# A change to a kernel

A Trainium2 kernel in raw Bass. Each change is traced through the code before it is run; then its result is given, and at the end why.

## The inputs

From the reference program:

~~~python
kernel_name = 'mk_metaformer_d2_conv_nchw128_r4_e8d652'
~~~

The reference program's inputs, by name, type and shape:

~~~text
x: float32 [8, 32, 64, 64]
L0_conv_w1_real: float32 [32, 32, 32, 32]
L0_conv_w1_imag: float32 [32, 32, 32, 32]
L0_conv_w2_real: float32 [32, 32, 32, 32]
L0_conv_w2_imag: float32 [32, 32, 32, 32]
L0_ffn_gate_w: float32 [16, 32]
L0_ffn_gate_b: float32 [16]
L0_ffn_weight1: float32 [16, 33, 128]
L0_ffn_weight2: float32 [16, 129, 32]
L1_conv_w_d: float32 [32, 32, 9]
L1_conv_b_d: float32 [32]
L1_conv_w_u: float32 [32, 32, 9]
L1_conv_b_u: float32 [32]
L1_conv_w_r: float32 [32, 32, 9]
L1_conv_b_r: float32 [32]
L1_conv_w_l: float32 [32, 32, 9]
L1_conv_b_l: float32 [32]
L1_ffn_gate_w: float32 [16, 32]
L1_ffn_gate_b: float32 [16]
L1_ffn_weight1: float32 [16, 33, 128]
L1_ffn_weight2: float32 [16, 129, 32]
~~~

## The kernel

This version passes the check below. Parts that the changes do not touch are left out, as marked.

~~~python
from contextlib import ExitStack
import numpy as np
import concourse.bass as bass
from concourse import mybir
B, C, H, W = 8, 32, 64, 64
P = 128
BL, BH = P // C, B * C // P
TOK = H * W
KY = W // 2
NE, NHID = 16, 128
Q = 4
QRUN = 5
HO = H // Q
TAPS = 9
NT = TOK // P
BANK = 512
NW = 4
WRUN = W // NW
HB, MO = B // 2, P // 2
KYC = 4
NCH = KY // KYC
X8 = H // 2 // Q
WCOLS = 2 * X8 * KYC * 2 * C
NF = BH * TOK
LN_C_EPS, LN_T_EPS = (1e-6, 1e-6), 1e-5
MASKED = -3.0e38
F32 = mybir.dt.float32
BF16 = mybir.dt.bfloat16
ALU = mybir.AluOpType
ACT = mybir.ActivationFunctionType
AX_X = mybir.AxisListType.X
def build_kernel(nc, x_in, dft, wspec, conv_w, conv_b, gate_w, gate_b, w1, w2, b2, own, out):
    with ExitStack() as ctx:
        def sb(name, shape, dt=F32):
            return ctx.enter_context(nc.sbuf_tensor(name, shape, dt))
        def sem(name):
            return ctx.enter_context(nc.semaphore(name))
        RA, RB, RCD = sb("RA", [P, NF]), sb("RB", [P, NF]), sb("RCD", [P, 2 * NF])
        RC, RD = RCD[:, 0:NF], RCD[:, NF:2 * NF]
        RE = sb("RE", [P, 3 * WCOLS])
        PS = ctx.enter_context(nc.psum_tensor("PS", [P, 8, BANK], F32))
        dft_sb = sb("dft_sb", [P, 6, P])
        centre, ident, fwd_w, fwd_h, inv_h, inv_w = (dft_sb[:, i, :] for i in range(6))
# ... lines 44 to 51 left out
        eps_sb = sb("eps_sb", [P, 2])
        sums, std, rstd = sb("sums", [P, 256]), sb("std", [P, 256]), sb("rstd", [P, 256])
        cand, top8 = sb("cand", [P, 4 * 8]), sb("top8", [P, 8])
        negmax, expsum, rsum = sb("negmax", [P, 1]), sb("expsum", [P, 1]), sb("rsum", [P, 1])
# ... lines 56 to 60 left out
        espread = sb("espread", [P, B, C])
        warm = sb("warm", [P, P], BF16)
        s_x = [sem(f"x_loaded{i}") for i in range(8)]
        s_dft, s_par = sem("dft_loaded"), sem("params_loaded")
        s_w1 = [sem(f"w1_loaded{i}") for i in range(2)]
        s_wc = [sem(f"wspec_loaded{i}") for i in range(3)]
        s_xr = sem("x_reloaded")
        s_set, s_zero = sem("memsets_done"), sem("xb_zeroed")
        s_gp, s_gpc = sem("gate_projected"), sem("gate_copied")
        s_cen, s_sq, s_sum = sem("ln_centred"), sem("squared"), sem("summed")
        s_xc, s_sqp = sem("centred_copied"), sem("squared_pool")
        s_std, s_rec, s_nrm = sem("std_ready"), sem("rstd_ready"), sem("ln_normed")
        s_full, s_da, s_dd = sem("group_full"), sem("group_drained_act"), sem("group_drained_dve")
        s_f2, s_xba, s_xbd = sem("spectrum_full"), sem("xb_written_act"), sem("xb_written_dve")
        s_mix, s_ma, s_md = sem("mixed"), sem("mix_drained_act"), sem("mix_drained_dve")
        s_t0, s_t1 = sem("products_re_turned"), sem("products_im_turned")
        s_tmp, s_comb = sem("products_im_copied"), sem("products_combined")
# ... lines 78 to 81 left out
        s_ld, s_pm = sem("logits_drained"), sem("top8_of_quarter")
        s_mx, s_nm, s_rep = sem("top8_found"), sem("negmax_ready"), sem("top8_replaced")
        s_exp, s_rs, s_msk = sem("exps_ready"), sem("rsum_ready"), sem("weights_masked")
        s_wt, s_wtd = sem("weights_turned"), sem("weights_scaled")
        s_rt, s_rr = sem("rsum_turned"), sem("rsum_row_copied")
        s_rb, s_rp = sem("rsum_spread"), sem("rsum_rep_copied")
        s_pl, s_pc = sem("pooled_full"), sem("pooled_copied")
# ... lines 89 to 92 left out
        s_ff, s_fd = sem("follower_full"), sem("follower_drained")
# ... lines 94 to 102 left out
        N_SET, N_PAR = 6, 6
        def blk(region, n):
            return region[:, n * P:(n + 1) * P]
        def banks(b0, nb):
            return PS[:, b0:b0 + nb, :].rearrange("p k c -> p (k c)")
        XB = RB[:, :].rearrange("p (s x z r q b) -> p s x z r q b", s=2, x=X8, z=2 * KYC, r=2, q=Q)
        Z = RCD[:, :].rearrange("p (c x w n) -> p c x w n", c=NCH, x=X8, w=2)
        V = RA[:, :].rearrange("p (c x a r n) -> p c x a r n", c=NCH, x=X8, a=2, r=2)
        V_of_b = RA[:, :].rearrange("p (c m b) -> p c m b", c=NCH, b=B)
        WR = RE[:, :].rearrange("p (s a x y n) -> p s a x y n", s=3, a=2, x=X8, y=KYC)
        imtmp = RE[:, 0:2 * 1024].rearrange("p (s n) -> p s n", s=2)
        square = RE[:, 2 * WCOLS:3 * WCOLS].rearrange("p (s n) -> p s n", s=2)
        LT = RD[:, 0:TOK].rearrange("p (t h n) -> p t h n", h=BH, t=NT)
        L = (RB[:, 0:TOK], RC[:, 0:TOK])
        L2, E = RD[:, 0:TOK], RD[:, TOK:2 * TOK]
        WTOK = RE[:, 0:WCOLS].rearrange("p (t n) -> p t n", t=NT)
        XW = RD.rearrange("p (i b o v) -> p i b o v", i=Q, b=B, o=HO)
        XV = RE[:, 0:NF].rearrange("p (j b o v) -> p j b o v", j=Q, b=B, o=HO)
        XF = RB[:, :].rearrange("p (v j b o) -> p (v j) b o", v=HO, j=Q, b=B)
        CO = RD.rearrange("p (k i w t o) -> p k i w t o", k=NW, i=Q, w=WRUN, t=BH)
# ... lines 123 to 128 left out
        def by_run(ap, k):
            return ap.rearrange("p (h w) -> p h w", w=W)[:, :, W - WRUN * (k + 1):W - WRUN * k]
        def run_rows(ap):
            return ap.rearrange("p (h w) -> p h w", w=WRUN)
        T1_GROUP, T1_BANK = (0, 1, 4, 5, 2, 3, 6, 7), (0, 2, 4, 6, 0, 2, 0, 2)
        T1_ON_ACT = (2, 4, 6)
        G_LT = (8, 12)
        LN0, EX0 = (0, 16), (8, 24)
        POOL_GROUPS = (1, 3, 5)
        LNS, EXS = (0, 13), (8, 21)
        def slot(j):
            return banks(2 * (j % 4), 2)
        def wait_rows_turned(eng, j):
            on_act = sum(i in T1_ON_ACT for i in range(j + 1))
            if j in T1_ON_ACT:
                eng.wait_ge(s_da, on_act)
            else:
                eng.wait_ge(s_dd, j + 1 - on_act)
        def turn_slot(g):
            return banks(2 * (g % 2), 2)
        def dft_slot(g):
            return banks(4 + 2 * (g % 2), 2)
        def f1_pairs(g, i):
            o = RC.rearrange("p (t k r h) -> p t k r h", t=BH, k=KY, r=2)[:, g // 4, :, :, 16 * (g % 4):16 * (g % 4) + 16]
            return [(o, i.rearrange("p (h r k) -> p k r h", r=2, k=KY))]
        def t1_pairs(j):
            g = T1_GROUP[j]
            return [(RA[:, 1024 * g:1024 * g + 1024].rearrange("p (n a c) -> p n a c", n=8, a=2),
                     banks(T1_BANK[j], 2).rearrange("p (a n c) -> p n a c", a=2, n=8))]
        def xb_pairs(c, first):
            pairs = []
            for bl in (first, first + 1):
                for q in range(Q):
                    i = PS[C * bl:C * bl + C, 2 * (c % 2):2 * (c % 2) + 2, :].rearrange(
                        "p h (z q r x) -> p q x z r h", q=Q, r=2, x=X8)
                    o = XB[C * q:C * q + C, c % 2, :, :, :, q].rearrange("p x z r (b h) -> p b x z r h", h=BH)
                    pairs.append((o[:, bl], i[:, q]))
            return pairs
        def z_bank(c, k):
            return RCD[:, 2048 * c + BANK * k:2048 * c + BANK * (k + 1)]
# ... lines 169 to 176 left out
        def if2_pairs(g):
            o = RD.rearrange("p (t h r k) -> p t r h k", t=BH, h=H, r=2)[:, g % 2, :, :, 8 * (g // 2):8 * (g // 2) + 8]
            return [(o, dft_slot(g).rearrange("p (k r h) -> p r h k", k=8, r=2))]
        def t3_pairs(g):
            return [(RB[:, 1024 * g:1024 * g + 1024].rearrange("p (n a c) -> p n a c", n=8, a=2),
                     turn_slot(g).rearrange("p (a n c) -> p n a c", a=2, n=8))]
        def xw_pairs(g, i):
            i = i.rearrange("p (b o i v) -> p i b o v", b=BL, o=4, i=Q)
            o = XW[:, :, :, 4 * (g % 4):4 * (g % 4) + 4, :].rearrange("p i (b t) o v -> p t i b o v", t=BH)
            return [(o[:, g // 4], i)]
        FED = (5, 9)
        def ln_slot(g):
            return banks(2 * (g % 4), 2)
# ... lines 190 to 194 left out
        def part(x, l, g):
            if l == 0:
                return x[:, 1024 * g:1024 * g + 1024]
            return by_run(x, g)
        CW = (E, RC[:, TOK:2 * TOK])
        def centred(l, g):
            return RB[:, 1024 * (7 - g):1024 * (8 - g)] if l else RA[:, 1024 * g:1024 * g + 1024]
        def row_count(s, t):
            return 127 * (s // 2) + 63 * (s % 2) + t + 1
        def half_count(s, t, h):
            return 2 * row_count(s, t) - 1 + h
        def state_slot(s, u):
            return (u + 3 * (s % 2)) % 4
        def conv_bank(u, h):
            return PS[:, 2 * h + u % 2, 0:HB * HO].rearrange("p (b v) -> p b v", b=HB)
# ... lines 210 to 218 left out
        SRC, DST = (XW, XW, XV, XF), (XW, XW, XF, XF)
        MOVED = (6, 4, 3, 2)
        LAST_O = HO - sum(MOVED)
        def on_pool(n, m):
            return m == 3 or (m == 2 and n % 2 == 0)
# ... lines 224 to 231 left out
        def move_last_row(copy, j, u):
            i = Q - 1 - u
            return copy(XV[C * i:C * i + C, j, :, 0, :], state[C * j:C * j + C, state_slot(1, u), :, 1:1 + HO])
        def move_rows(eng, n, mine, sems):
            o1 = HO - sum(MOVED[:n])
            o0 = o1 - MOVED[n]
            eng.wait_ge(s_arc, 63 + 63 - Q * o0)
            for j in range(Q):
                for i in range(Q):
                    if mine(j, i):
                        eng.dma_start(XV[C * i:C * i + C, j, :, o0:o1, :],
                                      XW[C * j:C * j + C, i, :, o0:o1, :]).then_inc(sems[j], 16)
        def move_columns(eng, v0, v1, mine, done):
            k = NW - 1 - v0 // (HO // NW)
            w0 = Q * v0 % WRUN
            eng.wait_ge(s_arc, 3 * 63 - Q * LAST_O + 63 - Q * v0)
            for i in range(Q):
                for bl in range(BL):
                    if mine(i, bl):
                        eng.dma_start(CO[C * bl:C * bl + C, k, i, w0:w0 + Q * (v1 - v0)],
                                      XF[C * i:C * i + C, Q * v0:Q * v1, BH * bl:BH * bl + BH, :]
                                      ).then_inc(done, 16)
        def add_conv(eng, k, bh, done):
            x2 = by_run(RC[:, TOK * bh:TOK * (bh + 1)], k).rearrange("p (o i) w -> p o i w", i=Q)
            eng.tensor_tensor(X3[:, k, bh], CO[:, k, :, :, bh].rearrange("p i w o -> p o i w"), x2,
                              ALU.add).then_inc(done, 1)
        block = ctx.enter_context(nc.Block())
        @block.sync
        def _(sp):
            for g in range(8):
                sp.dma_start(RA[:, 1024 * g:1024 * g + 1024], x_in[:, 1024 * g:1024 * g + 1024]).then_inc(s_x[g], 16)
            for c in range(2):
                sp.dma_start(RE[:, WCOLS * c:WCOLS * (c + 1)], wspec[c]).then_inc(s_wc[c], 16)
            for o, i in ((conv_sb, conv_w), (gate_sb, gate_w), (gateb_sb, gate_b),
                         (w2_sb, w2), (b2_sb, b2), (own_sb, own)):
                sp.dma_start(o[:], i).then_inc(s_par, 16)
            sp.dma_start(w1_sb[:], w1[0]).then_inc(s_w1[0], 16)
            for c in range(2, NCH):
                if c == 2:
                    sp.wait_ge(s_sum, 8)
                else:
                    sp.wait_ge(s_mix, 4 * (c - 2))
                sp.dma_start(RE[:, WCOLS * (c % 3):WCOLS * (c % 3 + 1)], wspec[c]).then_inc(s_wc[c % 3], 16)
            sp.wait_ge(s_t0, NCH)
            sp.wait_ge(s_t1, NCH)
            sp.dma_start(RC, x_in).then_inc(s_xr, 16)
            sp.wait_ge(s_bz, 1)
            for p in (0, 2 * C, 3 * C):
                sp.dma_start(brow[p:p + 1], conv_b).then_inc(s_brow, 16)
            sp.wait_ge(s_h, 1)
            sp.dma_start(w1_sb[:], w1[1]).then_inc(s_w1[1], 16)
            for n in range(len(MOVED)):
                move_rows(sp, n, lambda j, i: i < 2, s_ph)
            for k in range(3):
                move_columns(sp, 12 - 4 * k, 16 - 4 * k, lambda i, bl: True, s_co[k])
            move_columns(sp, 2, 4, lambda i, bl: True, s_co[3])
            move_columns(sp, 0, 2, lambda i, bl: not on_pool(i, bl), s_co[3])
            for i in range(2 * NW):
                halves = out.rearrange("p (k t a n) -> p k a t n", k=NW, t=BH, a=2)
                done = RA[:, :].rearrange("p (k t a n) -> p k a t n", k=NW, t=BH, a=2)
                sp.wait_ge(s_ad, 16 + 2 * (i + 1))
                sp.dma_start(halves[:, i // 2, i % 2], done[:, i // 2, i % 2]).then_inc(s_out, 16)
            sp.wait_ge(s_out, 16 * 2 * NW)
        @block.gpsimd
        def _(pool):
            pool.memset(RB[:, :], 0.0).then_inc(s_zero, 1)
            def squares(l):
                for g in POOL_GROUPS:
                    pool.wait_ge(s_xc, 8 * l + g + 1)
                    pool.wait_ge(s_sum, EX0[l] + g - 1)
                    xc = centred(l, g)
                    pool.tensor_tensor(square[:, 1, 0:1024], xc, xc, ALU.mult).then_inc(s_sqp, 1)
            def split_bias():
                pool.wait_ge(s_mix, 4 * 6)
                pool.memset(brow, 0.0).then_inc(s_bz, 1)
                pool.wait_ge(s_brow, 16 * 3)
                pool.tensor_copy(biasT[:, :, :], brow).then_inc(s_split, 1)
                pool.wait_ge(s_split, 1)
                pool.tensor_tensor(rest, brow, biasT[:, :, :], ALU.subtract).then_inc(s_split, 1)
                pool.wait_ge(s_split, 2)
                pool.tensor_copy(biasT[2 * C:P], rest[2 * C:P]).then_inc(s_split, 1)
                pool.wait_ge(s_split, 3)
                pool.tensor_tensor(brow[3 * C:P], rest[3 * C:P], biasT[3 * C:P], ALU.subtract).then_inc(s_split, 1)
                pool.wait_ge(s_split, 4)
                pool.tensor_copy(biasT[3 * C:P], brow[3 * C:P]).then_inc(s_split, 1)
            split_bias()
            squares(0)
            pool.memset(state, 0.0).then_inc(s_pad, 1)
            for n in range(len(MOVED)):
                move_rows(pool, n, lambda j, i: i >= 2, s_php)
            for k in range(NW - 1):
                pool.wait_ge(s_co[k], 16 * Q * BL)
                for bh in range(BH):
                    add_conv(pool, k, bh, s_x3)
            move_columns(pool, 0, 2, on_pool, s_cop)
            squares(1)
        @block.tensor
        def _(pe):
            def row_tiles(region, n, lhs, rhs):
                for a in range(2):
                    own = slice(MO * a, MO * (a + 1))
                    out = region[:, BANK * a + MO * n:BANK * a + MO * (n + 1)]
                    if rhs is None:
                        m = pe.transpose(out, lhs[own], ident[own, own])
                    else:
                        m = pe.matmul(out, lhs[own], rhs[own, own], start=True, stop=True)
                return m
# ... lines 339 to 345 left out
            def centre_group(ln, g):
                if ln == 0:
                    pe.wait_ge(s_x[g], 16)
                else:
                    pe.wait_ge(s_ad, 4 * g + 3 if g < 2 else 16)
                if g >= 4:
                    pe.wait_ge(s_fd, 8 * ln + g - 3)
                for n in range(8):
                    if ln == 0:
                        src = blk(RA, 8 * g + n)
                    else:
                        first = 1024 * g + BANK * (n // Q)
                        src = RC[:, first + n % Q:first + BANK:Q]
                    if ln == 0:
                        m = pe.matmul(blk(ln_slot(g), n), src, centre, start=True, stop=True)
                        continue
                    for a in range(2):
                        own = slice(MO * a, MO * (a + 1))
                        m = pe.matmul(blk(ln_slot(g), n)[own], src[:, own], centre, start=True, stop=True)
                m.then_inc(s_cen, 1)
            def keep_warm(bank, n):
                for _ in range(n):
                    pe.matmul(PS[:, bank, 0:P], warm[:, :], warm[:, :], start=True, stop=True)
            def norm_tokens(ln, follow):
                def follower(g):
                    pe.wait_ge(s_nrm, 8 * ln + g + 1)
                    follow(g).then_inc(s_ff, 1)
                if ln == 1:
                    follower(0)
                for g in range(2 * ln, 4):
                    centre_group(ln, g)
                for g in range(ln, 8):
                    if ln == 1 and g == 6:
                        pe.wait_ge(s_fd, 8 + 5)
                        keep_warm(0, 20)
                    follower(g)
                    if 1 <= g < 5:
                        centre_group(ln, g + 3)
            pe.wait_ge(s_set, N_SET)
            keep_warm(7, 42)
            pe.wait_ge(s_dft, 16)
            def dft_w(g):
                for n in range(8):
                    m = pe.matmul(blk(ln_slot(g), n), blk(RD, 8 * g + n), fwd_w, start=True, stop=True)
                return m
            norm_tokens(0, dft_w)
            def turn_rows_of_spectrum(j):
                for n in range(8):
                    m = row_tiles(banks(T1_BANK[j], 2), n, blk(RC, 8 * T1_GROUP[j] + n), None)
                m.then_inc(s_full, 1)
            pe.wait_ge(s_fd, 5)
            turn_rows_of_spectrum(0)
            pe.wait_ge(s_fd, 6)
            turn_rows_of_spectrum(1)
            pe.wait_ge(s_fd, 8)
            turn_rows_of_spectrum(2)
            turn_rows_of_spectrum(3)
            def project_gates():
                wait_rows_turned(pe, 3)
                pe.wait_ge(s_par, 16 * N_PAR)
                for l in range(2):
                    m = pe.matmul(PS[:, 6 + l, 0:BL * NE], centre, gate_sb[:, l, :], start=True, stop=True)
                m.then_inc(s_gp, 1)
            def spectrum(c):
                if c == 0:
                    wait_rows_turned(pe, 0)
                    keep_warm(0, 16)
                    wait_rows_turned(pe, 2)
                elif c == 1:
                    wait_rows_turned(pe, 1)
                elif c < 6:
                    wait_rows_turned(pe, c + 2)
# ... lines 418 to 425 left out
                                      start=True, stop=True)
                m.then_inc(s_f2, 1)
            def mix(c):
                pe.wait_ge(s_xbd, c + 1)
                pe.wait_ge(s_xba, c + 1)
                if c < 4:
                    turn_rows_of_spectrum(4 + c)
                pe.wait_ge(s_wc[c % 3], 16 * (c // 3 + 1))
                for k in range(4):
                    if c >= 1:
                        pe.wait_ge(s_md if k < 2 else s_ma, 2 * (c - 1) + k % 2 + 1)
                    elif k >= 2:
                        pe.wait_ge(s_gpc, 1)
                    for n in range(8):
                        x, y = divmod(8 * k + n, KYC)
                        for a in range(2):
                            o = PS[64 * a:64 * a + 64, 4 + k, :].rearrange("p (x w y o) -> p x y w o", x=2, w=2, y=KYC)
                            m = pe.matmul(o[:, x % 2, y],
                                          XB[:, c % 2, x, 2 * y + a].rearrange("p r q b -> p (r q b)"),
                                          WR[:, c % 3, a, x, y, :], start=True, stop=True)
                    m.then_inc(s_mix, 1)
# ... lines 447 to 467 left out
            def turn(g, ins):
                for n, lhs in enumerate(ins):
                    m = row_tiles(turn_slot(g), n, lhs, None)
                m.then_inc(s_tf, 1)
            def turn_spectrum(c):
                pe.wait_ge(s_comb, max(c + 1, NCH - 1))
                if c >= 2:
                    pe.wait_ge(s_td, c - 1)
                turn(c, [V_of_b[:, c, :, BH * bl + bh] for bh in range(BH) for bl in range(BL)])
            def dft_h(g):
                pe.wait_ge(s_td, 2 * (g // 2) + 2)
                if g >= 2:
                    pe.wait_ge(s_dr, g - 1)
                for n in range(8):
                    m = pe.matmul(blk(dft_slot(g), n), blk(RB, KY * (g % 2) + 8 * (g // 2) + n), inv_h,
                                  start=True, stop=True)
                m.then_inc(s_df, 1)
# ... lines 485 to 515 left out
            def experts(l):
# ... lines 517 to 555 left out
                                              start=(t == 0), stop=(t == NT - 1))
                    return m
                for g in range(4):
                    pe.wait_ge(s_msk, 4 * l + g + 1)
                    if g >= 2:
                        pe.wait_ge(s_wtd, 4 * l + g - 1)
                    for n in range(8):
# ... lines 563 to 637 left out
            experts(1)
        @block.scalar
        def _(act):
            act.dma_start(dft_sb[:], dft).then_inc(s_dft, 16)
            def root(n, first, width, eps):
                act.wait_ge(s_sum, n + 1)
                act.activation(std[:, first:first + width], sums[:, first:first + width], ACT.Sqrt, bias=eps,
                               scale=1.0 / C).then_inc(s_std, 1)
            def norm_tokens(ln, pairs):
                def drain_follower(g):
                    act.wait_ge(s_ff, 8 * ln + g + 1)
                    for o, i in pairs(g, ln_slot(g)):
                        m = act.copy(o, i)
                    m.then_inc(s_fd, 1)
                for g in range(8):
                    if ln == 0 and g == 4:
                        drain_follower(0)
                    if ln == 0 and g >= 4:
                        drain_follower(g - 3)
                    act.wait_ge(s_cen, 8 * ln + g + 1)
                    if LN0[ln] + g >= 2:
                        act.wait_ge(s_sum, LN0[ln] + g - 1)
                    act.activation(square[:, g % 2, 0:1024], ln_slot(g), ACT.Square).then_inc(s_sq, 1)
                    if ln == 1:
                        if g >= 2:
                            drain_follower(g - 2)
                        root(LN0[1] + g, 32 * g, 32, eps_sb[:, 0:1])
                    elif g >= 1:
                        root(LN0[0] + g - 1, 32 * (g - 1), 32, eps_sb[:, 0:1])
                if ln == 0:
                    root(LN0[0] + 7, 224, 32, eps_sb[:, 0:1])
                    drain_follower(5)
                for g in range(6, 8):
                    drain_follower(g)
            def drain(j, pairs):
                act.wait_ge(s_full, j + 1)
                for o, i in pairs(j):
                    m = act.copy(o, i)
                m.then_inc(s_da, 1)
            act.wait_ge(s_set, N_SET)
            norm_tokens(0, f1_pairs)
            drain(2, t1_pairs)
            def spread(c):
                act.wait_ge(s_f2, c + 1)
                if c == 0:
                    act.wait_ge(s_zero, 1)
                if c >= 2:
                    act.wait_ge(s_mix, 4 * (c - 1))
                for o, i in xb_pairs(c, 2):
                    m = act.copy(o, i)
                m.then_inc(s_xba, 1)
            spread(0)
            for c in range(NCH):
# ... lines 691 to 697 left out
            for c in range(NCH):
                act.wait_ge(s_t1, c + 1)
                if c >= 2:
                    act.wait_ge(s_comb, c - 1)
                act.copy(imtmp[:, c % 2, :], banks(4 * (c % 2) + 2, 2)).then_inc(s_tmp, 1)
            for first, pairs in ((0, t2_pairs), (8, t3_pairs)):
                for g in range(8):
                    act.wait_ge(s_tf, first + g + 1)
                    for o, i in pairs(g):
                        m = act.copy(o, i)
                    m.then_inc(s_td, 1)
            def experts(l):
                for g in range(8):
                    act.wait_ge(s_pr, 8 * l + g + 1)
                    xc = PS[:, 4 * (g % 2):4 * (g % 2) + 4, 0:384].rearrange("p k (j n) -> p k j n", j=2)[:, :, :, 0:P]
                    t0, bh = 8 * (g // 2), g % 2
                    raw = PS[:, 4 * (g % 2):4 * (g % 2) + 4, 0:384].rearrange("p k (j n) -> p k j n", j=2)[:, :, :, P:]
                    act.copy(LT[:, t0:t0 + 8, bh, :].rearrange("p (k j) n -> p k j n", j=2), raw)
                    if g not in POOL_GROUPS:
                        act.wait_ge(s_sum, EX0[l] + g - 1)
                        act.activation(square[:, g % 2, 0:1024].rearrange("p (k j n) -> p k j n", k=4, j=2), xc,
                                       ACT.Square).then_inc(s_sq, 1)
                    act.copy(centred(l, g).rearrange("p (k j n) -> p k j n", k=4, j=2), xc).then_inc(s_xc, 1)
                    if g >= 1:
                        root(EX0[l] + g - 1, 32 * (g - 1), 32, eps_sb[:, 1:2])
                root(EX0[l] + 7, 224, 32, eps_sb[:, 1:2])
                for j in range(G_LT[l], G_LT[l] + 4):
                    act.wait_ge(s_full, j + 1)
                    o, i = lt_pair(l, j)
                    act.activation(o, i, ACT.Identity, bias=gateb_sb[:, l:l + 1]).then_inc(s_ld, 1)
                act.wait_ge(s_nm, l + 1)
                act.activation(E, L[l], ACT.Exp, bias=negmax[:, :], accum_out=expsum[:, :]).then_inc(s_exp, 1)
                act.wait_ge(s_rt, l + 1)
                act.copy(rs_row[:, :], PS[0:1, 6, 0:P]).then_inc(s_rr, 1)
                act.wait_ge(s_rb, l + 1)
                act.copy(rs_rep[:, :], PS[0:C, 7, 0:P]).then_inc(s_rp, 1)
                act.wait_ge(s_h, l + 1)
                act.activation(hid[:, :, :].rearrange("p e b -> p (e b)"), PS[:, 6, 0:P], ACT.Gelu).then_inc(s_g, 1)
# ... lines 736 to 740 left out
                def fetch(s, q, u):
                    act.activation(rowb[:, u], row_at(SRC[s], s, q, u), ACT.Identity).then_inc(s_row, 1)
                def archive(q, u):
                    act.copy(row_at(DST[s], s, q, u), state[:, state_slot(s, u), :, 1:1 + HO]).then_inc(s_arc, 1)
# ... lines 745 to 748 left out
                def hand_over(u):
                    for j in range(1 if u == Q - 1 else 0, Q):
                        move_last_row(act.copy, j, u).then_inc(s_lm, 1)
# ... lines 752 to 755 left out
                def last(u):
                    act.wait_ge(s_st, half_count(s, H - Q + u, 1))
                    hand_over(u) if s == 1 else archive(HO - 1, u)
# ... lines 759 to 785 left out
        def _(dve):
# ... lines 787 to 792 left out
            def norm_tokens(ln):
                def total(g):
                    dve.wait_ge(s_sq, LNS[ln] + g + 1)
                    dve.tensor_reduce(sums[:, 32 * g:32 * g + 32],
                                      square[:, g % 2, 0:1024].rearrange("p (a c) -> p a c", c=C), AX_X,
                                      ALU.add).then_inc(s_sum, 1)
                def norm(g, between=None):
                    r = rstd[:, 32 * g:32 * g + 32]
                    dve.wait_ge(s_std, LN0[ln] + g + 1)
                    dve.reciprocal(r, std[:, 32 * g:32 * g + 32]).then_inc(s_rec, 1)
                    dve.wait_ge(s_rec, LN0[ln] + g + 1)
                    if ln == 0:
                        m = dve.tensor_tensor(RD[:, 1024 * g:1024 * g + 1024].rearrange("p (a c) -> p a c", c=C),
                                              ln_slot(g).rearrange("p (a c) -> p a c", c=C),
                                              r.unsqueeze(2).to_broadcast([P, 32, C]), ALU.mult)
                    else:
                        for hb in range(2):
                            if hb == 1 and between is not None:
                                total(between)
                            k = slice(BANK * hb, BANK * (hb + 1))
                            m = dve.tensor_tensor(
                                RA[:, 1024 * g:1024 * g + 1024][:, k].rearrange("p (b j c) -> p j b c", b=BL, j=Q),
                                ln_slot(g)[:, k].rearrange("p (j b c) -> p j b c", b=BL, j=Q),
                                r[:, 16 * hb:16 * hb + 16].rearrange("p (j b) -> p j b", b=BL).unsqueeze(3)
                                .to_broadcast([P, Q, BL, C]), ALU.mult)
                    m.then_inc(s_nrm, 1)
                def add_experts(first, last):
                    for k in range(first, last):
                        ch, bh = divmod(k, 2)
                        x2 = RC[:, TOK * bh + BANK * ch:TOK * bh + BANK * (ch + 1)]
                        dve.wait_ge(s_sc, k + 1)
                        dve.tensor_tensor(x2, PS[:, 4 + k % 4, :], x2, ALU.add).then_inc(s_ad, 1)
                if ln == 0:
                    total(0)
                    total(1)
                    norm(0)
                    total(2)
                    norm(1)
                    total(3)
                    norm(2)
                else:
                    add_experts(0, FED[0] + 1)
                    total(0)
                    add_experts(FED[0] + 1, FED[1] + 1)
                    norm(0)
                    total(1)
                    add_experts(FED[1] + 1, 16)
                    norm(1)
                    total(2)
                    for g in range(2, 8):
                        norm(g, g + 1 if g < 7 else None)
                for g in range(3, 8 if ln == 0 else 3):
                    if g < 7:
                        total(g + 1)
                    norm(g)
            def drain(j, pairs):
                dve.wait_ge(s_full, j + 1)
                for o, i in pairs(j):
                    m = dve.tensor_copy(o, i)
                m.then_inc(s_dd, 1)
            norm_tokens(0)
            for j in (0, 1, 3):
                drain(j, t1_pairs)
            def spread(c):
                dve.wait_ge(s_f2, c + 1)
                if c == 0:
                    dve.wait_ge(s_zero, 1)
                if c >= 2:
                    dve.wait_ge(s_mix, 4 * (c - 1))
                for o, i in xb_pairs(c, 0):
                    m = dve.tensor_copy(o, i)
                m.then_inc(s_xbd, 1)
            spread(0)
            dve.wait_ge(s_gp, 1)
            dve.tensor_copy(proj[:, :, P:], PS[:, 6:8, 0:BL * NE]).then_inc(s_gpc, 1)
            for c in range(NCH):
# ... lines 869 to 872 left out
                for k in (0, 1):
                    dve.wait_ge(s_mix, 4 * c + k + 1)
                    dve.tensor_copy(z_bank(c, k), PS[:, 4 + k, :]).then_inc(s_md, 1)
            dve.tensor_copy(proj[:, :, 0:P], centre.unsqueeze(1).to_broadcast([P, 2, P])).then_inc(s_gpc, 1)
            for c in range(NCH):
                dve.wait_ge(s_t0, c + 1)
                dve.wait_ge(s_tmp, c + 1)
                by_re = banks(4 * (c % 2), 2).rearrange("p (a x r n) -> p x a r n", x=X8, a=2, r=2)
                by_im = imtmp[:, c % 2, :].rearrange("p (a x r n) -> p x a r n", x=X8, a=2, r=2)
                dve.tensor_tensor(V[:, c, :, :, 0, :], by_re[:, :, :, 0, :], by_im[:, :, :, 1, :], ALU.subtract)
                dve.tensor_tensor(V[:, c, :, :, 1, :], by_re[:, :, :, 1, :], by_im[:, :, :, 0, :],
                                  ALU.add).then_inc(s_comb, 1)
            for g in range(8):
                dve.wait_ge(s_df, g + 1)
                for o, i in if2_pairs(g):
# ... lines 888 to 894 left out
            def experts(l):
# ... lines 896 to 930 left out
                dve.tensor_scalar(negmax[:, :], top8[:, 0:1], -1.0, None, ALU.mult).then_inc(s_nm, 1)
                dve.match_replace(L2, top8[:, :], L[l], MASKED).then_inc(s_rep, 1)
                dve.wait_ge(s_exp, l + 1)
                dve.reciprocal(rsum[:, :], expsum[:, :]).then_inc(s_rs, 1)
                dve.wait_ge(s_rep, l + 1)
                def mask(g):
                    left, exps = part(L2, l, g), part(E, l, g)
                    chosen = CW[l][:, 1024 * g:1024 * g + 1024]
                    dve.scalar_tensor_tensor(out=run_rows(chosen) if l else chosen, in0=left, scalar=MASKED / 2,
                                             in1=exps, op0=ALU.is_le, op1=ALU.mult).then_inc(s_msk, 1)
                def weigh(g):
                    dve.wait_ge(s_wt, 4 * l + g + 1)
                    dve.tensor_tensor(WTOK[:, 8 * g:8 * g + 8, :].rearrange("p t (h b e) -> p t h b e", h=BH, e=NE),
                                      banks(2 * (g % 2), 2).rearrange("p (h t b e) -> p t h b e", h=BH, t=8, e=NE),
                                      rstd[:, 64 * g:64 * g + 64].rearrange("p (t h b) -> p t h b", t=8, h=BH)
                                      .unsqueeze(4).to_broadcast([P, 8, BH, BL, NE]),
                                      ALU.mult).then_inc(s_wtd, 1)
                mask(0)
                mask(1)
                if l == 1:
                    mask(2)
                    mask(3)
                weigh(0)
                if l == 0:
                    mask(2)
                weigh(1)
                if l == 0:
                    mask(3)
                weigh(2)
                weigh(3)
                dve.wait_ge(s_pl, l + 1)
# ... lines 962 to 1010 left out
def dft_tables():
    f = np.float64
    centre = np.eye(P, dtype=f) - np.kron(np.eye(BL), np.full((C, C), 1.0 / C))
# ... lines 1014 to 1021 left out
    fwd_h = fwd_h.transpose(0, 1, 2, 3, 5, 4).reshape(P, P)
    inv = np.array([[c, s], [-s, c]])
    inv_h = inv.transpose(3, 0, 1, 2).reshape(2, Q, X8, 2, 2, H)
    inv_h = inv_h.transpose(2, 0, 3, 1, 4, 5).reshape(P, P)
    a = 2 * np.pi * np.outer(ky, w) / W
    twice = np.where(ky == 0, 1.0, 2.0)[:, None]
    inv_w = np.kron(np.eye(2), np.concatenate([twice * np.cos(a), -twice * np.sin(a)], 0))
# ... lines 1029 to 1038 left out
def kernel(**inputs):
# ... lines 1040 to 1046 left out
    conv_b = np.stack([np.tile(a[f"L1_conv_b_{s}"], Q) for s in "durl"], 0)[None]
# ... lines 1048 to 1051 left out
    gate_b = np.stack([np.tile(a[f"L{l}_ffn_gate_b"], B) for l in range(2)], 1)
# ... lines 1053 to 1060 left out
    args = [nc.dram_tensor(k, v.shape, F32, kind="ExternalInput").ap() for k, v in arrays.items()]
    args.append(nc.dram_tensor("out", (P, NF), F32, kind="ExternalOutput").ap())
# ... lines 1063 to 1068 left out
~~~

## The check

Each version is built for the chip and then run in the instruction-level simulator with its race detector on. The run must end, and the outputs must be finite and agree with the reference within bounds. A version can fail by a data race, a semaphore race, a deadlock, NaN or inf, wrong values, a read of memory that it has not written, or a refusal by the build. The simulator fills memory that was never written with NaN and refuses most reads of bytes that still belong to an earlier tile.

## Change 1, to the kernel above

~~~diff
--- before.py
+++ after.py
@@ -61,6 +61,7 @@
         espread = sb("espread", [P, B, C])
         warm = sb("warm", [P, P], BF16)
         s_x = [sem(f"x_loaded{i}") for i in range(8)]
+        s_xh, s_ctr = sem("x0_second_half_loaded"), sem("centre_loaded")
         s_dft, s_par = sem("dft_loaded"), sem("params_loaded")
         s_w1 = [sem(f"w1_loaded{i}") for i in range(2)]
         s_wc = [sem(f"wspec_loaded{i}") for i in range(3)]
@@ -70,6 +71,8 @@
         s_cen, s_sq, s_sum = sem("ln_centred"), sem("squared"), sem("summed")
         s_xc, s_sqp = sem("centred_copied"), sem("squared_pool")
         s_std, s_rec, s_nrm = sem("std_ready"), sem("rstd_ready"), sem("ln_normed")
+        s_fdd, s_t2d, s_mixh = sem("last_follower_half_drained"), sem("group2_half_drained"), sem("spread0_first_half")
+        s_mixd = sem("spread0_first_half_dve")
         s_full, s_da, s_dd = sem("group_full"), sem("group_drained_act"), sem("group_drained_dve")
         s_f2, s_xba, s_xbd = sem("spectrum_full"), sem("xb_written_act"), sem("xb_written_dve")
         s_mix, s_ma, s_md = sem("mixed"), sem("mix_drained_act"), sem("mix_drained_dve")
@@ -82,6 +85,7 @@
         s_ld, s_pm = sem("logits_drained"), sem("top8_of_quarter")
         s_mx, s_nm, s_rep = sem("top8_found"), sem("negmax_ready"), sem("top8_replaced")
         s_exp, s_rs, s_msk = sem("exps_ready"), sem("rsum_ready"), sem("weights_masked")
+        s_exl, s_mskp = sem("exps_of_left"), sem("weights_masked_pool")
         s_wt, s_wtd = sem("weights_turned"), sem("weights_scaled")
         s_rt, s_rr = sem("rsum_turned"), sem("rsum_row_copied")
         s_rb, s_rp = sem("rsum_spread"), sem("rsum_rep_copied")
@@ -107,10 +111,12 @@
             return PS[:, b0:b0 + nb, :].rearrange("p k c -> p (k c)")
         XB = RB[:, :].rearrange("p (s x z r q b) -> p s x z r q b", s=2, x=X8, z=2 * KYC, r=2, q=Q)
         Z = RCD[:, :].rearrange("p (c x w n) -> p c x w n", c=NCH, x=X8, w=2)
-        V = RA[:, :].rearrange("p (c x a r n) -> p c x a r n", c=NCH, x=X8, a=2, r=2)
-        V_of_b = RA[:, :].rearrange("p (c m b) -> p c m b", c=NCH, b=B)
+        V = RA[:, :].rearrange("p (c b r y q) -> p c r b y q", c=NCH, b=B, r=2, q=Q)
+        V_of_b = RA[:, :].rearrange("p (c b m) -> p c b m", c=NCH, b=B)
         WR = RE[:, :].rearrange("p (s a x y n) -> p s a x y n", s=3, a=2, x=X8, y=KYC)
         imtmp = RE[:, 0:2 * 1024].rearrange("p (s n) -> p s n", s=2)
+        def im_of(c):
+            return imtmp[:, c % 2, :].rearrange("p (r b y q) -> p r b y q", r=2, b=B, q=Q)
         square = RE[:, 2 * WCOLS:3 * WCOLS].rearrange("p (s n) -> p s n", s=2)
         LT = RD[:, 0:TOK].rearrange("p (t h n) -> p t h n", h=BH, t=NT)
         L = (RB[:, 0:TOK], RC[:, 0:TOK])
@@ -155,14 +161,14 @@
             g = T1_GROUP[j]
             return [(RA[:, 1024 * g:1024 * g + 1024].rearrange("p (n a c) -> p n a c", n=8, a=2),
                      banks(T1_BANK[j], 2).rearrange("p (a n c) -> p n a c", a=2, n=8))]
-        def xb_pairs(c, first):
+        def xb_pairs(c, first, x0=0, x1=X8):
             pairs = []
             for bl in (first, first + 1):
                 for q in range(Q):
                     i = PS[C * bl:C * bl + C, 2 * (c % 2):2 * (c % 2) + 2, :].rearrange(
                         "p h (z q r x) -> p q x z r h", q=Q, r=2, x=X8)
                     o = XB[C * q:C * q + C, c % 2, :, :, :, q].rearrange("p x z r (b h) -> p b x z r h", h=BH)
-                    pairs.append((o[:, bl], i[:, q]))
+                    pairs.append((o[:, bl, x0:x1], i[:, q, x0:x1]))
             return pairs
         def z_bank(c, k):
             return RCD[:, 2048 * c + BANK * k:2048 * c + BANK * (k + 1)]
@@ -255,11 +261,20 @@
             x2 = by_run(RC[:, TOK * bh:TOK * (bh + 1)], k).rearrange("p (o i) w -> p o i w", i=Q)
             eng.tensor_tensor(X3[:, k, bh], CO[:, k, :, :, bh].rearrange("p i w o -> p o i w"), x2,
                               ALU.add).then_inc(done, 1)
+        def mask(eng, l, g, done):
+            left, exps = part(L2, l, g), part(E, l, g)
+            chosen = CW[l][:, 1024 * g:1024 * g + 1024]
+            eng.scalar_tensor_tensor(out=run_rows(chosen) if l else chosen, in0=left, scalar=MASKED / 2,
+                                     in1=exps, op0=ALU.is_le, op1=ALU.mult).then_inc(done, 1)
         block = ctx.enter_context(nc.Block())
         @block.sync
         def _(sp):
-            for g in range(8):
+            sp.dma_start(RA[:, 0:BANK], x_in[:, 0:BANK]).then_inc(s_x[0], 16)
+            sp.dma_start(RA[:, BANK:2 * BANK], x_in[:, BANK:2 * BANK]).then_inc(s_xh, 16)
+            for g in range(1, 8):
                 sp.dma_start(RA[:, 1024 * g:1024 * g + 1024], x_in[:, 1024 * g:1024 * g + 1024]).then_inc(s_x[g], 16)
+                if g == 1:
+                    sp.dma_start(dft_sb[:, 1:6, :], dft[:, 1:6, :]).then_inc(s_dft, 16)
             for c in range(2):
                 sp.dma_start(RE[:, WCOLS * c:WCOLS * (c + 1)], wspec[c]).then_inc(s_wc[c], 16)
             for o, i in ((conv_sb, conv_w), (gate_sb, gate_w), (gateb_sb, gate_b),
@@ -301,6 +316,12 @@
                     pool.wait_ge(s_sum, EX0[l] + g - 1)
                     xc = centred(l, g)
                     pool.tensor_tensor(square[:, 1, 0:1024], xc, xc, ALU.mult).then_inc(s_sqp, 1)
+            def masks(l):
+                for g in (2, 3):
+                    pool.wait_ge(s_exl, 2 * l + g - 1)
+                    chosen = CW[l][:, 1024 * g:1024 * g + 1024]
+                    pool.tensor_tensor(run_rows(chosen) if l else chosen, part(E, l, g), part(L2, l, g),
+                                       ALU.subtract).then_inc(s_mskp, 1)
             def split_bias():
                 pool.wait_ge(s_mix, 4 * 6)
                 pool.memset(brow, 0.0).then_inc(s_bz, 1)
@@ -317,6 +338,7 @@
             split_bias()
             squares(0)
             pool.memset(state, 0.0).then_inc(s_pad, 1)
+            masks(0)
             for n in range(len(MOVED)):
                 move_rows(pool, n, lambda j, i: i >= 2, s_php)
             for k in range(NW - 1):
@@ -325,6 +347,7 @@
                     add_conv(pool, k, bh, s_x3)
             move_columns(pool, 0, 2, on_pool, s_cop)
             squares(1)
+            masks(1)
         @block.tensor
         def _(pe):
             def row_tiles(region, n, lhs, rhs):
@@ -352,6 +375,8 @@
                     pe.wait_ge(s_fd, 8 * ln + g - 3)
                 for n in range(8):
                     if ln == 0:
+                        if g == 0 and n == Q:
+                            pe.wait_ge(s_xh, 16)
                         src = blk(RA, 8 * g + n)
                     else:
                         first = 1024 * g + BANK * (n // Q)
@@ -366,6 +391,10 @@
             def keep_warm(bank, n):
                 for _ in range(n):
                     pe.matmul(PS[:, bank, 0:P], warm[:, :], warm[:, :], start=True, stop=True)
+            def turn_rows_of_spectrum(j):
+                for n in range(8):
+                    m = row_tiles(banks(T1_BANK[j], 2), n, blk(RC, 8 * T1_GROUP[j] + n), None)
+                m.then_inc(s_full, 1)
             def norm_tokens(ln, follow):
                 def follower(g):
                     pe.wait_ge(s_nrm, 8 * ln + g + 1)
@@ -378,26 +407,26 @@
                     if ln == 1 and g == 6:
                         pe.wait_ge(s_fd, 8 + 5)
                         keep_warm(0, 20)
+                    if ln == 0 and g == 6:
+                        pe.wait_ge(s_fd, 5)
+                        turn_rows_of_spectrum(0)
                     follower(g)
                     if 1 <= g < 5:
                         centre_group(ln, g + 3)
             pe.wait_ge(s_set, N_SET)
-            keep_warm(7, 42)
-            pe.wait_ge(s_dft, 16)
+            keep_warm(7, 24)
+            pe.wait_ge(s_ctr, 16)
             def dft_w(g):
+                if g == 0:
+                    pe.wait_ge(s_dft, 16)
                 for n in range(8):
                     m = pe.matmul(blk(ln_slot(g), n), blk(RD, 8 * g + n), fwd_w, start=True, stop=True)
                 return m
             norm_tokens(0, dft_w)
-            def turn_rows_of_spectrum(j):
-                for n in range(8):
-                    m = row_tiles(banks(T1_BANK[j], 2), n, blk(RC, 8 * T1_GROUP[j] + n), None)
-                m.then_inc(s_full, 1)
-            pe.wait_ge(s_fd, 5)
-            turn_rows_of_spectrum(0)
             pe.wait_ge(s_fd, 6)
             turn_rows_of_spectrum(1)
             pe.wait_ge(s_fd, 8)
+            pe.wait_ge(s_fdd, 1)
             turn_rows_of_spectrum(2)
             turn_rows_of_spectrum(3)
             def project_gates():
@@ -411,6 +440,7 @@
                     wait_rows_turned(pe, 0)
                     keep_warm(0, 16)
                     wait_rows_turned(pe, 2)
+                    pe.wait_ge(s_t2d, 1)
                 elif c == 1:
                     wait_rows_turned(pe, 1)
                 elif c < 6:
@@ -426,15 +456,22 @@
                                       start=True, stop=True)
                 m.then_inc(s_f2, 1)
             def mix(c):
-                pe.wait_ge(s_xbd, c + 1)
-                pe.wait_ge(s_xba, c + 1)
-                if c < 4:
-                    turn_rows_of_spectrum(4 + c)
+                if c == 0:
+                    pe.wait_ge(s_mixh, 1)
+                    pe.wait_ge(s_mixd, 1)
+                else:
+                    pe.wait_ge(s_xbd, c + 1)
+                    pe.wait_ge(s_xba, c + 1)
+                    if c < 4:
+                        turn_rows_of_spectrum(4 + c)
                 pe.wait_ge(s_wc[c % 3], 16 * (c // 3 + 1))
                 for k in range(4):
                     if c >= 1:
                         pe.wait_ge(s_md if k < 2 else s_ma, 2 * (c - 1) + k % 2 + 1)
-                    elif k >= 2:
+                    elif k == 2:
+                        pe.wait_ge(s_xbd, 1)
+                        pe.wait_ge(s_xba, 1)
+                        turn_rows_of_spectrum(4)
                         pe.wait_ge(s_gpc, 1)
                     for n in range(8):
                         x, y = divmod(8 * k + n, KYC)
@@ -473,7 +510,7 @@
                 pe.wait_ge(s_comb, max(c + 1, NCH - 1))
                 if c >= 2:
                     pe.wait_ge(s_td, c - 1)
-                turn(c, [V_of_b[:, c, :, BH * bl + bh] for bh in range(BH) for bl in range(BL)])
+                turn(c, [V_of_b[:, c, BH * bl + bh] for bh in range(BH) for bl in range(BL)])
             def dft_h(g):
                 pe.wait_ge(s_td, 2 * (g // 2) + 2)
                 if g >= 2:
@@ -556,7 +593,10 @@
                                               start=(t == 0), stop=(t == NT - 1))
                     return m
                 for g in range(4):
-                    pe.wait_ge(s_msk, 4 * l + g + 1)
+                    if g < 2:
+                        pe.wait_ge(s_msk, 2 * l + g + 1)
+                    else:
+                        pe.wait_ge(s_mskp, 2 * l + g - 1)
                     if g >= 2:
                         pe.wait_ge(s_wtd, 4 * l + g - 1)
                     for n in range(8):
@@ -638,7 +678,7 @@
             experts(1)
         @block.scalar
         def _(act):
-            act.dma_start(dft_sb[:], dft).then_inc(s_dft, 16)
+            act.dma_start(centre, dft[:, 0, :]).then_inc(s_ctr, 16)
             def root(n, first, width, eps):
                 act.wait_ge(s_sum, n + 1)
                 act.activation(std[:, first:first + width], sums[:, first:first + width], ACT.Sqrt, bias=eps,
@@ -647,6 +687,8 @@
                 def drain_follower(g):
                     act.wait_ge(s_ff, 8 * ln + g + 1)
                     for o, i in pairs(g, ln_slot(g)):
+                        if ln == 0 and g == 7:
+                            o, i = o[:, 0:KY // 2], i[:, 0:KY // 2]
                         m = act.copy(o, i)
                     m.then_inc(s_fd, 1)
                 for g in range(8):
@@ -675,15 +717,22 @@
                     m = act.copy(o, i)
                 m.then_inc(s_da, 1)
             act.wait_ge(s_set, N_SET)
+            act.activation(std[:, 255:256], eps_sb[:, 0:1], ACT.Sqrt, bias=eps_sb[:, 0:1], scale=1.0 / C)
             norm_tokens(0, f1_pairs)
-            drain(2, t1_pairs)
+            act.wait_ge(s_full, 3)
+            for o, i in t1_pairs(2):
+                act.copy(o[:, 0:Q], i[:, 0:Q]).then_inc(s_da, 1)
             def spread(c):
                 act.wait_ge(s_f2, c + 1)
                 if c == 0:
                     act.wait_ge(s_zero, 1)
                 if c >= 2:
                     act.wait_ge(s_mix, 4 * (c - 1))
-                for o, i in xb_pairs(c, 2):
+                if c == 0:
+                    for o, i in xb_pairs(c, 2, 0, X8 // 2):
+                        m = act.copy(o, i)
+                    m.then_inc(s_mixh, 1)
+                for o, i in xb_pairs(c, 2, 0 if c else X8 // 2):
                     m = act.copy(o, i)
                 m.then_inc(s_xba, 1)
             spread(0)
@@ -699,7 +748,8 @@
                 act.wait_ge(s_t1, c + 1)
                 if c >= 2:
                     act.wait_ge(s_comb, c - 1)
-                act.copy(imtmp[:, c % 2, :], banks(4 * (c % 2) + 2, 2)).then_inc(s_tmp, 1)
+                im = banks(4 * (c % 2) + 2, 2).rearrange("p (y r q b) -> p r b y q", r=2, q=Q, b=B)
+                act.copy(im_of(c), im).then_inc(s_tmp, 1)
             for first, pairs in ((0, t2_pairs), (8, t3_pairs)):
                 for g in range(8):
                     act.wait_ge(s_tf, first + g + 1)
@@ -727,6 +777,10 @@
                     act.activation(o, i, ACT.Identity, bias=gateb_sb[:, l:l + 1]).then_inc(s_ld, 1)
                 act.wait_ge(s_nm, l + 1)
                 act.activation(E, L[l], ACT.Exp, bias=negmax[:, :], accum_out=expsum[:, :]).then_inc(s_exp, 1)
+                act.wait_ge(s_rep, l + 1)
+                for g in (2, 3):
+                    left = part(L2, l, g)
+                    act.activation(left, left, ACT.Exp, bias=negmax[:, :]).then_inc(s_exl, 1)
                 act.wait_ge(s_rt, l + 1)
                 act.copy(rs_row[:, :], PS[0:1, 6, 0:P]).then_inc(s_rr, 1)
                 act.wait_ge(s_rb, l + 1)
@@ -851,15 +905,26 @@
                     m = dve.tensor_copy(o, i)
                 m.then_inc(s_dd, 1)
             norm_tokens(0)
-            for j in (0, 1, 3):
-                drain(j, t1_pairs)
+            drain(0, t1_pairs)
+            dve.wait_ge(s_ff, 8)
+            for o, i in f1_pairs(7, ln_slot(7)):
+                dve.tensor_copy(o[:, KY // 2:], i[:, KY // 2:]).then_inc(s_fdd, 1)
+            drain(1, t1_pairs)
+            dve.wait_ge(s_full, 3)
+            for o, i in t1_pairs(2):
+                dve.tensor_copy(o[:, Q:], i[:, Q:]).then_inc(s_t2d, 1)
+            drain(3, t1_pairs)
             def spread(c):
                 dve.wait_ge(s_f2, c + 1)
                 if c == 0:
                     dve.wait_ge(s_zero, 1)
                 if c >= 2:
                     dve.wait_ge(s_mix, 4 * (c - 1))
-                for o, i in xb_pairs(c, 0):
+                if c == 0:
+                    for o, i in xb_pairs(c, 0, 0, X8 // 2):
+                        m = dve.tensor_copy(o, i)
+                    m.then_inc(s_mixd, 1)
+                for o, i in xb_pairs(c, 0, 0 if c else X8 // 2):
                     m = dve.tensor_copy(o, i)
                 m.then_inc(s_xbd, 1)
             spread(0)
@@ -877,11 +942,10 @@
             for c in range(NCH):
                 dve.wait_ge(s_t0, c + 1)
                 dve.wait_ge(s_tmp, c + 1)
-                by_re = banks(4 * (c % 2), 2).rearrange("p (a x r n) -> p x a r n", x=X8, a=2, r=2)
-                by_im = imtmp[:, c % 2, :].rearrange("p (a x r n) -> p x a r n", x=X8, a=2, r=2)
-                dve.tensor_tensor(V[:, c, :, :, 0, :], by_re[:, :, :, 0, :], by_im[:, :, :, 1, :], ALU.subtract)
-                dve.tensor_tensor(V[:, c, :, :, 1, :], by_re[:, :, :, 1, :], by_im[:, :, :, 0, :],
-                                  ALU.add).then_inc(s_comb, 1)
+                by_re = banks(4 * (c % 2), 2).rearrange("p (y r q b) -> p r b y q", r=2, q=Q, b=B)
+                by_im = im_of(c)
+                dve.tensor_tensor(V[:, c, 0], by_re[:, 0], by_im[:, 1], ALU.subtract)
+                dve.tensor_tensor(V[:, c, 1], by_re[:, 1], by_im[:, 0], ALU.add).then_inc(s_comb, 1)
             for g in range(8):
                 dve.wait_ge(s_df, g + 1)
                 for o, i in if2_pairs(g):
@@ -933,11 +997,6 @@
                 dve.wait_ge(s_exp, l + 1)
                 dve.reciprocal(rsum[:, :], expsum[:, :]).then_inc(s_rs, 1)
                 dve.wait_ge(s_rep, l + 1)
-                def mask(g):
-                    left, exps = part(L2, l, g), part(E, l, g)
-                    chosen = CW[l][:, 1024 * g:1024 * g + 1024]
-                    dve.scalar_tensor_tensor(out=run_rows(chosen) if l else chosen, in0=left, scalar=MASKED / 2,
-                                             in1=exps, op0=ALU.is_le, op1=ALU.mult).then_inc(s_msk, 1)
                 def weigh(g):
                     dve.wait_ge(s_wt, 4 * l + g + 1)
                     dve.tensor_tensor(WTOK[:, 8 * g:8 * g + 8, :].rearrange("p t (h b e) -> p t h b e", h=BH, e=NE),
@@ -945,17 +1004,10 @@
                                       rstd[:, 64 * g:64 * g + 64].rearrange("p (t h b) -> p t h b", t=8, h=BH)
                                       .unsqueeze(4).to_broadcast([P, 8, BH, BL, NE]),
                                       ALU.mult).then_inc(s_wtd, 1)
-                mask(0)
-                mask(1)
-                if l == 1:
-                    mask(2)
-                    mask(3)
+                for g in range(2):
+                    mask(dve, l, g, s_msk)
                 weigh(0)
-                if l == 0:
-                    mask(2)
                 weigh(1)
-                if l == 0:
-                    mask(3)
                 weigh(2)
                 weigh(3)
                 dve.wait_ge(s_pl, l + 1)
@@ -1022,7 +1074,7 @@
     fwd_h = fwd_h.transpose(0, 1, 2, 3, 5, 4).reshape(P, P)
     inv = np.array([[c, s], [-s, c]])
     inv_h = inv.transpose(3, 0, 1, 2).reshape(2, Q, X8, 2, 2, H)
-    inv_h = inv_h.transpose(2, 0, 3, 1, 4, 5).reshape(P, P)
+    inv_h = inv_h.transpose(3, 0, 2, 1, 4, 5).reshape(P, P)
     a = 2 * np.pi * np.outer(ky, w) / W
     twice = np.where(ky == 0, 1.0, 2.0)[:, None]
     inv_w = np.kron(np.eye(2), np.concatenate([twice * np.cos(a), -twice * np.sin(a)], 0))
~~~

### Trace

1. Hunks in order.
- Semaphores added: `s_xh`, `s_ctr`, `s_fdd`, `s_t2d`, `s_mixh`, `s_mixd`, `s_exl`, `s_mskp`.
- `V`, `V_of_b`, `im_of`: RA and imtmp laid out as (b r y q) and (r b y q).
- `xb_pairs`: gains an x range. `mask` moves to the outer scope.
- sp: x group 0 comes in two halves, and dft rows 1:6 move here. act loads `centre`.
- pool: `masks(l)` for g = 2, 3.
- PE: wait on `s_xh`; row turn 0 moved before follower 6; 24 warm matmuls; `s_fdd`, `s_t2d`; `mix(0)` split; waits on `s_msk`/`s_mskp`.
- act and DVE: halves of follower 7, of row turn 2 and of spread(0); early Sqrt; `im` copy; Exp of L2 in place.
- DVE: combine rewritten, masks 2, 3 gone. `inv_h` transpose changed.

2. Loads. `s_x[0]` covers RA columns 0:512 and `s_xh` 512:1024. PE reads `blk(RA, n)`; n = 4 starts at 512, and `if g == 0 and n == Q` waits there. `centre` is row 0, loaded under `s_ctr` and waited for before the first centring. Rows 1..5 arrive under `s_dft`; the first printed user is `fwd_w` in `dft_w(0)`, which waits. `ident` is first used by row turn 0, later on PE. DVE's late copy of `centre` follows PE's `s_cen` transitively.

3. Early Sqrt writes `std[:, 255:256]`; root 7 rewrites 224:256 and DVE reads that. Root 7 waits for `s_sum` 8, which needs `s_sq` 8 from a later ScalarE instruction; the Trainium skill's PSUM page calls the ScalarE queue strict FIFO. The write order holds. `eps_sb` is read after `s_set`; the memsets themselves lie in left-out lines.

4. Row turn 0 early: does it clobber a slot? It writes banks 0, 1, last `ln_slot(4)`. `s_fd` 5 means followers 0..4 are drained. It reads RC 0:1024: t = 0, k 0..7, all h, so followers 0..3. Could the wait block? Act drains follower 4 at loop g = 7 before waiting for `s_cen` 8; that needs `s_ff` 5, already issued by PE. DVE drains turn 0 into RA only after all its norms, so every centring has read RA. No cycle.

5. Follower 7: act takes k 0..15, DVE k 16..31, of RC h 48..63, t = 1. Writes are disjoint. PE's turns 2 and 3 wait for `s_fd` 8 and `s_fdd` 1. DVE gets there by drain(0), `s_ff` 8; PE issues follower 7 without needing DVE past its norms. Banks 6, 7 are rewritten by turn 3, after both waits.

6. Turn 2: act copies n 0..3, DVE n 4..7, of banks 4, 5. One pair, so `s_da` and `s_t2d` rise by one each. `spectrum(0)` waits for `s_da` 1 and `s_t2d` 1; `mix(0)` writes banks 4, 5 afterwards. Act's wait `s_full` 3 equals the old j + 1.

7. In steps 5 and 6 act and DVE may read the same banks at once, all partitions. Is that a fault? The PSUM page says that on the chip ScalarE reads beside VectorE reads of one bank and quadrant collide, and can give wrong data. No line orders the two copies, so this hazard remains open for silicon. The bytes read are disjoint and neither engine writes those banks; the PE writes are ordered by `s_ff`/`s_full` before and by the drain semaphores after. As a memory race there is no write in the pair. Whether the race detector counts two reads as a bank conflict cannot be settled from the printed lines.

8. spread(0) and mix(0). x runs 0..3, then 4..7. For k = 0, n = 0..7 gives x 0, 1; k = 1 gives x 2, 3; k = 2, 3 gives 4..7. PE waits `s_mixh`, `s_mixd` for the first half, and `s_xbd` 1, `s_xba` 1 before k = 2. Turn 4 overwrites banks 0, 1 only after those, when every read of the spectrum in those banks is over. `s_gpc` 1 precedes bank 6; k = 3 follows in order. `s_mix` still rises by four, and in c ≥ 1 turn 4 + c is unchanged. The interleaving of spectrum and mix is left out, but the new waits are met by spread(0), which each engine runs early.

9. Combine. Old PSUM order (a x r q b); new name y = (a x), 16 values, so (y r q b) = 16·2·4·8 = 1024. `V[:, c, 0]` is [p, b, y, q], like `by_re[:, 0]` and `by_im[:, 1]`; three free dims, as the old x, a, n. The signs are preserved. The im copy has four free dims on input, as `xb_pairs` does (x z r h), and a dense output. act fills the same 1024 columns; `s_tmp` and `s_comb` still guard reuse of imtmp.

10. Does `inv_h` match? After its reshape the axes are (a, q, x, r_in, r_out, h). Old (2,0,3,1) is (x, a, r, q), the old V order. New (3,0,2,1) is (r, a, x, q), exactly m = (r y q). `V_of_b[:, c, b]` yields 128 contiguous m values, which the transpose puts on partitions. The layouts agree.

11. Masks. DVE does g = 0, 1: `s_msk` reaches 2 at l = 0 and 4 at l = 1; PE waits 1, 2, 3, 4. Act increments `s_exl` to 2 and 4; pool waits 1, 2, then 3, 4; PE waits for `s_mskp` 1, 2, 3, 4. Every printed count meets its wait; left-out waits on `s_msk` cannot be checked.

12. Value: chosen = E − exp(L2 − max). L2 is L, except top entries at −3e38. Both Exps use one `negmax` and the same function, so unselected entries subtract equal bits and give 0; selected ones subtract exp(−3e38) = 0 and keep E. No infinity arises.

13. Ordering of L2: act waits `s_rep` l + 1 before overwriting parts 2, 3; DVE reads only parts 0, 1, in columns for l = 0 and in runs for l = 1. Pool reads E after `s_exl`, later on the in-order ScalarE queue than E's own write. For l = 0 the output is E in place; for l = 1 it is RC[TOK:2·TOK]. Could a residual add still be reading that? Pool's adds precede it on the same partitions, and the chain to `s_rep` passes through DVE's later top8 and logits, which need X3. Shapes: `run_rows(chosen)` is 64 × 16, as `by_run`. SBUF operands only, as GpSimd needs.

14. Deadlock through pool: masks(0) follows squares(0) and a memset; it needs act after `s_rep`. DVE issues match_replace before its `s_exp` wait, and weigh(2) waits for PE, which waits for pool. None of those wait back on the moves that follow masks(0).

15. Weighing: counts, layouts and aliases close. The riskiest new access is the pair of simultaneous act and DVE PSUM reads; every later PE write to those banks is closed against DVE's half by `pe.wait_ge(s_fdd, 1)` and `pe.wait_ge(s_t2d, 1)`, and against act's by `s_fd` 8 and `s_da` 1. If the detector counts two reads of one bank, the failure would be B. A pass is the more likely result.

Verdict before the run: it passes the check (chance of passing: 76 in 100).

### Result

The version failed with a data race.

~~~text
PsumBankConflict: PSUM bank conflict (core 0): Activation READ(PS) and the earlier DVE READ(PS) both use PSUM bank 6, partitions 0-31, and nothing orders them: the earlier instruction is DVE instruction #32 and engine Activation is only synchronized with DVE instructions through #30.
Prior Instruction I-6724 : DVE TensorCopy wait:S[follower_full]>=8 out=[dt.float32@RCD_set+6192:[[16384, 128], [64, 32], [1, 16]]] in=[dt.float32@PS_set+3088:[[4096, 128], [1, 16], [32, 2], [64, 16]]]  update:S[last_follower_half_drained]++1
Current Instruction I-5815 : ACT TensorCopy wait:S[follower_full]>=8 out=[dt.float32@RCD_set+4144:[[16384, 128], [64, 32], [1, 16]]] in=[dt.float32@PS_set+3072:[[4096, 128], [1, 16], [32, 2], [64, 16]]]  update:S[follower_drained]++1
~~~

## Trying a fix

Step 7 named this pair: DVE's offset 3088 and ScalarE's 3072 both start in bank 6 and span banks 6 and 7. Turn 2 repeats the slip in banks 4 and 5. A repair must divide each slot by bank; that keeps both engines working without a new wait.

~~~diff
--- before.py
+++ after.py
@@ -689,5 +689,5 @@
                     for o, i in pairs(g, ln_slot(g)):
                         if ln == 0 and g == 7:
-                            o, i = o[:, 0:KY // 2], i[:, 0:KY // 2]
+                            o, i = o[:, :, :, 0:8], i[:, :, :, 0:8]
                         m = act.copy(o, i)
                     m.then_inc(s_fd, 1)
@@ -722,5 +722,5 @@
             act.wait_ge(s_full, 3)
             for o, i in t1_pairs(2):
-                act.copy(o[:, 0:Q], i[:, 0:Q]).then_inc(s_da, 1)
+                act.copy(o[:, :, 0], i[:, :, 0]).then_inc(s_da, 1)
             def spread(c):
                 act.wait_ge(s_f2, c + 1)
@@ -909,9 +909,9 @@
             dve.wait_ge(s_ff, 8)
             for o, i in f1_pairs(7, ln_slot(7)):
-                dve.tensor_copy(o[:, KY // 2:], i[:, KY // 2:]).then_inc(s_fdd, 1)
+                dve.tensor_copy(o[:, :, :, 8:], i[:, :, :, 8:]).then_inc(s_fdd, 1)
             drain(1, t1_pairs)
             dve.wait_ge(s_full, 3)
             for o, i in t1_pairs(2):
-                dve.tensor_copy(o[:, Q:], i[:, Q:]).then_inc(s_t2d, 1)
+                dve.tensor_copy(o[:, :, 1], i[:, :, 1]).then_inc(s_t2d, 1)
             drain(3, t1_pairs)
             def spread(c):
~~~

In follower 7, eight h rows of 64 columns fill one bank, so ScalarE gets bank 6 and DVE bank 7. In turn 2, index a selects bank 4 or 5. Both halves still cover every element, and counts stay the same. The outputs now interleave but remain disjoint, as the XB writes already do. The main remaining risk is a hidden fault in the later masks or left-out lines; a pass is likely. Chance of passing: 83 in 100.

The patched version passed the check.

The run confirms the bank split for both pairs; the patched version was not run on a chip. It cures the fault: both engines still share each drain, and no wait is added. Nothing of the change is given up, and the printed code shows no other place to mend. "A repair must divide each slot by bank" is too strong, since a split by partition quadrant, or a wait between the copies, would also serve. The turn 2 hunk was not tested alone.

## Why change 1 failed

The deciding rule comes from the message and the Trainium skill's PSUM page: two engines may not use one bank and quadrant at once, reads against reads included. Before the change ScalarE alone drained follower 7 and turn 2, so each of these two results had one reader. A run on a chip would go wrong if the copies overlap: the page measures such reads raising `PSUM_COLLISION` and mostly returning wrong data.

The trace in hindsight. Step 7 went wrong in its weighing. It found both places and cited the page's rule, then retreated to "As a memory race there is no write in the pair" and said that the detector's view "cannot be settled from the printed lines". Disjoint bytes do not help, since the page keeps engines apart by bank and quadrant.

For a chip, only whether the copies overlap in time was open. That the halves share banks was certain: `"p (h r k) -> p k r h"` and `"p (a n c) -> p n a c"` show that neither k nor n selects the bank. Step 15 then judged a pass more likely although it knew of a pair that nothing orders.

Step 8 closed `spread(0)` without asking whether its two readers meet in one bank and quadrant, though that place is sound: `xb_pairs` with first 2 on ScalarE and 0 on DVE reads partitions 64 to 127 and 0 to 63, which are different quadrants.

Row turn 2 was likewise an unordered pair on shared banks; in the patched version its copies are still unordered but share no bank.

To carry over. When two engines use PSUM with nothing ordering them, as when a drain is split between ScalarE and VectorE, work out which banks and 32-partition quadrants each one reaches, and count a shared bank and quadrant as a conflict, two reads included.
